# A change to a kernel

A Trainium2 kernel in Tile for eight cores. Each change is traced through the code before it is run; then its result is given, and at the end why.

## The reference

~~~python
import numpy as np
import jax
import jax.numpy as jnp
def _softmax(x, axis=-1):
    return jax.nn.softmax(x, axis=axis)
def _gelu(x):
    return jax.nn.gelu(x, approximate=True)
def _silu(x):
    return jax.nn.silu(x)
def _sigmoid(x):
    return jax.nn.sigmoid(x)
def _layernorm(x, axis=-1, eps=1e-05):
    m = jnp.mean(x, axis=axis, keepdims=True)
    v = jnp.var(x, axis=axis, keepdims=True)
    return (x - m) / jnp.sqrt(v + eps)
def _scatter_add(tgt, idx, src, axis=0):
    return tgt.at[idx].add(src)
def _segment_sum(src, seg, n):
    return jax.ops.segment_sum(src, seg, n)
kernel_name = 'mk_adj_preln_d1_adj_r2_1bc152'
def setup_float32(seed: int=0):
    np.random.seed(seed)
    _w = jnp.asarray
    def _rec_inputs():
        import jax
        import jax.numpy as jnp
        _gk = jax.random.key(0)
        x = -0.0002928 + 1 * jax.random.normal(jax.random.fold_in(_gk, 1), (4096, 256), jnp.float32)
        _w = (1.0 + jnp.arange(4096, dtype=jnp.float32)) ** (-0.5)
        _w = _w / _w.mean()
        _pij = jnp.clip(0.00195312 * _w[:, None] * _w[None, :], 0.0, 1.0)
        _a = jax.random.uniform(jax.random.fold_in(_gk, 2), (4096, 4096)) < _pij
        _a = jnp.logical_or(_a, jnp.swapaxes(_a, -1, -2))
        _a = jnp.logical_or(_a, jnp.eye(4096, dtype=bool))
        _af = _a.astype(jnp.float32)
        _af = _af * jax.random.uniform(jax.random.fold_in(_gk, 3), (4096, 4096), jnp.float32, 0.05, 5.41998)
        adj = _af
        return (x, adj)
    x, adj = _rec_inputs()
    def _L0_gnn_setup():
        import jax, jax.numpy as jnp
        import numpy as np
        N = 4096
        D = 256
        key = jax.random.key(0)
        ks = jax.random.split(key, 6)
        s = 1.0 / np.sqrt(D)
        return {'x': jax.random.normal(ks[0], (N, D), jnp.float32), 'spatial_encoding': jax.random.normal(ks[1], (N, N), jnp.float32), 'edge_encoding': jax.random.normal(ks[2], (N, N), jnp.float32), 'Wq': jax.random.normal(ks[3], (D, D), jnp.float32) * s, 'bq': jnp.zeros((D,), jnp.float32), 'Wk': jax.random.normal(ks[4], (D, D), jnp.float32) * s, 'bk': jnp.zeros((D,), jnp.float32), 'Wv': jax.random.normal(ks[5], (D, D), jnp.float32) * s, 'bv': jnp.zeros((D,), jnp.float32)}
    _L0_gnn_all = _L0_gnn_setup()
    _L0_gnn_in = {k: v for k, v in _L0_gnn_all.items() if k in ('Wq', 'bq', 'Wk', 'bk', 'Wv', 'bv')}
    del _L0_gnn_all
    return {'x': x, 'adj': adj, 'L0_gnn_Wq': _L0_gnn_in['Wq'], 'L0_gnn_bq': _L0_gnn_in['bq'], 'L0_gnn_Wk': _L0_gnn_in['Wk'], 'L0_gnn_bk': _L0_gnn_in['bk'], 'L0_gnn_Wv': _L0_gnn_in['Wv'], 'L0_gnn_bv': _L0_gnn_in['bv']}
def reference_float32(x, adj, L0_gnn_Wq, L0_gnn_bq, L0_gnn_Wk, L0_gnn_bk, L0_gnn_Wv, L0_gnn_bv):
    import jax
    import jax.numpy as jnp
    def _L0_gnn_ref(x, spatial_encoding, edge_encoding, Wq, bq, Wk, bk, Wv, bv):
        import jax, jax.numpy as jnp
        import numpy as np
        N = 4096
        D = 256
        q = x @ Wq.T + bq
        k = x @ Wk.T + bk
        v = x @ Wv.T + bv
        scale = 1.0 / jnp.sqrt(jnp.asarray(q.shape[-1], q.dtype))
        a = q @ k.T * scale + spatial_encoding + edge_encoding
        attn = jax.nn.softmax(a, axis=-1)
        return attn @ v
    h = jnp.maximum(_layernorm(x, axis=-1), 0.0)
    x = x + _L0_gnn_ref(h, adj, adj, L0_gnn_Wq, L0_gnn_bq, L0_gnn_Wk, L0_gnn_bk, L0_gnn_Wv, L0_gnn_bv)
    return x
_drawn_inputs = setup_float32
def setup_float32(seed=0):
    import zlib
    import numpy as np
    out = dict(_drawn_inputs(seed))
    spreads = {'L0_gnn_bq': (0.0, 0.71), 'L0_gnn_bk': (0.0, 0.8), 'L0_gnn_bv': (0.0, 0.1)}
    factors = {}
    for name, (base, spread) in spreads.items():
        noise = np.random.default_rng([zlib.crc32(name.encode()), seed]).standard_normal(out[name].shape)
        drawn = base * np.exp(spread * noise) if base else spread * noise
        out[name] = jnp.asarray(drawn.astype(out[name].dtype))
    for name, factor in factors.items():
        out[name] = (out[name] * factor).astype(out[name].dtype)
    return out
def setup_inputs():
    return {k: jnp.asarray(v).astype(jnp.bfloat16) for k, v in setup_float32(0).items()}
def reference(**inputs):
    out = reference_float32(**{k: v.astype(jnp.float32) for k, v in inputs.items()})
    return jax.tree.map(lambda v: v.astype(jnp.bfloat16), out)
~~~

## The kernel

This version passes the check below.

~~~python
import concourse.bass as bass
from concourse import mybir
from concourse.masks import make_identity
F32 = mybir.dt.float32
BF16 = mybir.dt.bfloat16
U32 = mybir.dt.uint32
ALU = mybir.AluOpType
ACTF = mybir.ActivationFunctionType
AX = mybir.AxisListType
ENG = mybir.EngineType
GROUPS = [list(range(8))]
def input_shard_spec():
    return {}
def kernel(tc, ins, outs):
    nc = tc.nc
    x, adj = ins["x"], ins["adj"]
    Wq, bq, Wk = ins["L0_gnn_Wq"], ins["L0_gnn_bq"], ins["L0_gnn_Wk"]
    Wv, bv = ins["L0_gnn_Wv"], ins["L0_gnn_bv"]
    out = outs[0]
    pid_sp = nc.sync.partition_id()
    def after(one, other):
        tc.add_manual_dep(
            one.ins, other.ins.name,
            mybir.DependencyInfo(mybir.DependencyClass.Sync, mybir.DependencyReason.DATA), reason="dma order",
        )
    with (
        tc.tile_pool(name="const", bufs=1) as cp,
        tc.tile_pool(name="work", bufs=3) as wp,
        tc.tile_pool(name="psS", bufs=3, space=bass.MemoryType.PSUM) as psS,
        tc.tile_pool(name="psO", bufs=1, space=bass.MemoryType.PSUM) as psO,
        tc.tile_pool(name="psM", bufs=1, space=bass.MemoryType.PSUM) as psM,
        tc.manual_schedule(engines={ENG.PE, ENG.Activation, ENG.DVE, ENG.SP}),
    ):
        def big(name):
            return psS.tile([128, 1024], F32, name=name, tag="s")
        def small(name, shape=(128, 4), dt=F32):
            return psM.tile(list(shape), dt, name=name, tag="m")
        wq_sb = cp.tile([128, 2, 256], BF16, name="wq_sb")
        wk_sb = cp.tile([128, 2, 256], BF16, name="wk_sb")
        nc.scalar.dma_start(out=wq_sb[:], in_=Wq[:, :].rearrange("(h p) d -> p h d", p=128))
        nc.scalar.dma_start(out=wk_sb[:], in_=Wk[:, :].rearrange("(h p) d -> p h d", p=128))
        pid_act = nc.scalar.partition_id()
        xq = cp.tile([128, 2, 2, 256], BF16, name="xq")
        xv = x[:, :].rearrange("(a r b i p) d -> b a i r (p d)", a=4, r=8, b=2, i=32, p=2)
        for b in range(2):
            eng, pid = (nc.sync, pid_sp) if b == 0 else (nc.scalar, pid_act)
            eng.dma_start(
                out=xq[:, b].rearrange("q p d -> q (p d)"),
                in_=xv[b][:, :, bass.ds(pid, 1), :].rearrange("a i r e -> a i (r e)"),
            )
        adj_sb = [cp.tile([128, 4, 1024], BF16, name=f"adj{m}") for m in range(4)]
        av = adj[:, :].rearrange("(m r t j) (a k) -> m t a j r k", m=4, r=8, t=4, j=32, a=4)
        def load_adj(m, t, eng=nc.sync, pid=pid_sp):
            return eng.dma_start(
                out=adj_sb[m][:, t, :],
                in_=av[m, t][:, :, bass.ds(pid, 1), :].rearrange("a j r k -> a j (r k)"),
            )
        wv_sb = cp.tile([128, 2, 256], BF16, name="wv_sb")
        brow = cp.tile([1, 256], BF16, name="brow")
        bvb = cp.tile([128, 256], BF16, name="bvb")
        bvb3 = cp.tile([128, 128], BF16, name="bvb3")
        for t in range(3):
            load_adj(0, t)
        nc.gpsimd.dma_start(out=wv_sb[:], in_=Wv[:, :].rearrange("(h p) d -> p h d", p=128))
        nc.gpsimd.dma_start(out=brow[:], in_=bq[:].rearrange("(o d) -> o d", o=1))
        load_adj(0, 3, nc.gpsimd, nc.gpsimd.partition_id())
        eps = cp.tile([128, 1], F32, name="eps")
        nc.vector.memset(eps[:], 1e-5)
        ones = cp.tile([1, 8], BF16, name="ones")
        nc.vector.memset(ones[:], 1.0)
        junk = cp.tile([128, 2], F32, name="junk")
        nc.scalar.activation(out=junk[:, 0:1], in_=eps[:], func=ACTF.Abs_reciprocal_sqrt)
        zeros = cp.tile([128, 512], BF16, name="zeros")
        nc.vector.memset(zeros[:], 0.0)
        warm = psO.tile([128, 512], F32, name="warm", tag="O")
        def keep_busy(n, cols=512):
            for _ in range(n):
                nc.tensor.matmul(warm[:, 0:cols], lhsT=zeros[:, 0:128], rhs=zeros[:, 0:cols], start=True, stop=True)
        keep_busy(9)
        mr = cp.tile([128, 32], BF16, name="mr")
        nc.gpsimd.memset(mr[:], 0.0)
        ident = cp.tile([128, 128], BF16, name="ident")
        make_identity(nc, ident[:])
        m2i = cp.tile([128, 4], BF16, name="m2i")
        nc.gpsimd.tensor_scalar(out=m2i[:], in0=ident[:, 0:4], scalar1=-2.0, scalar2=None, op0=ALU.mult)
        V_own = cp.tile([128, 4, 2, 129], BF16, name="V_own")
        nc.gpsimd.memset(V_own[:, :, :, 128:129], 1.0)
        def unit(m, h):
            return 2 * max(m - 1, 0) + h
        xr = cp.tile([128, 256], BF16, name="xr")
        xr3 = cp.tile([128, 6, 128], BF16, name="xr3")
        hT_own = cp.tile([128, 2, 2, 128, 2], BF16, name="hT_own")
        sts, mvs, rss, hns = [], [], [], []
        for b in range(2):
            sts.append(wp.tile([128, 2, 6], F32, name="st", tag="st", bufs=2))
            mvs.append(wp.tile([128, 2, 2], F32, name="mv", tag="mv", bufs=2))
            rss.append(wp.tile([128, 2], F32, name="rs", tag="rs", bufs=2))
            hns.append(wp.tile([128, 2, 256], BF16, name="hn", tag="hn", bufs=2))
        def ln_stats(b, p):
            nc.vector.bn_stats(out=sts[b][:, p, :], in_=xq[:, b, p, :])
        def ln_std(b):
            for p in range(2):
                nc.vector.bn_aggr(out=mvs[b][:, p, :], in_=sts[b][:, p, :])
            nc.scalar.activation(
                out=rss[b][:], in_=mvs[b][:, :, 1], func=ACTF.Abs_reciprocal_sqrt, bias=eps[:], scale=1.0
            )
        def ln_scale(b):
            for p in range(2):
                nc.vector.tensor_scalar(
                    out=hns[b][:, p, :], in0=xq[:, b, p, :], scalar1=mvs[b][:, p, 0:1], scalar2=rss[b][:, p : p + 1],
                    op0=ALU.subtract, op1=ALU.mult,
                )
        def ln_flip(b, p):
            hps = psS.tile([128, 2, 128], BF16, name="hps", tag="s")
            for dh in range(2):
                nc.tensor.transpose(hps[:, dh, :], hns[b][:, p, 128 * dh : 128 * dh + 128], ident[:])
            return nc.scalar.activation(out=hT_own[:, b, :, :, p], in_=hps[:], func=ACTF.Relu)
        bqc = cp.tile([128, 2], BF16, name="bqc")
        bp = cp.tile([128, 2], F32, name="bp")
        ln_stats(0, 0)
        ln_stats(0, 1)
        ln_std(0)
        ln_scale(0)
        ln_stats(1, 0)
        ln_stats(1, 1)
        ln_flip(0, 0)
        ln_flip(0, 1)
        ln_std(1)
        ln_scale(1)
        A = cp.tile([128, 2, 256], BF16, name="A")
        aps = big("aps")
        for mh in range(2):
            for kh in range(2):
                nc.tensor.matmul(
                    aps[:, 256 * mh : 256 * mh + 256], lhsT=wq_sb[:, kh, 128 * mh : 128 * mh + 128],
                    rhs=wk_sb[:, kh, :], start=(kh == 0), stop=(kh == 1),
                )
        bps = small("bps")
        for h in range(2):
            nc.tensor.matmul(
                bps[:, h : h + 1], lhsT=brow[:, 128 * h : 128 * h + 128], rhs=ones[:, 0:1], start=True, stop=True
            )
        nc.scalar.copy(out=A[:].rearrange("d h e -> d (h e)"), in_=aps[:, 0:512])
        keep_busy(3)
        ln_flip(1, 0)
        last_relu = ln_flip(1, 1)
        wvT = cp.tile([128, 2, 256], BF16, name="wvT")
        wps = psS.tile([128, 2, 256], BF16, name="wps", tag="s")
        for vh in range(2):
            for dh in range(2):
                nc.tensor.transpose(
                    wps[:, dh, 128 * vh : 128 * vh + 128], wv_sb[:, vh, 128 * dh : 128 * dh + 128], ident[:]
                )
        nc.scalar.copy(out=wvT[:], in_=wps[:])
        nc.scalar.activation(out=junk[:, 1:2], in_=rss[1][:, 0:1], func=ACTF.Exp)
        nc.vector.tensor_copy(out=bqc[:], in_=bps[:, 0:2])
        bps2 = small("bps2")
        for eh in range(2):
            for kh in range(2):
                nc.tensor.matmul(
                    bps2[:, eh : eh + 1], lhsT=wk_sb[:, kh, 128 * eh : 128 * eh + 128], rhs=bqc[:, kh : kh + 1],
                    start=(kh == 0), stop=(kh == 1),
                )
        nc.vector.tensor_copy(out=bp[:], in_=bps2[:, 0:2])
        qp = cp.tile([128, 2, 2, 128, 2], BF16, name="qp")
        def q_proj(b):
            qps = big("qps")
            for eh in range(2):
                for dh in range(2):
                    nc.tensor.matmul(
                        qps[:, 256 * eh : 256 * eh + 256], lhsT=A[:, dh, 128 * eh : 128 * eh + 128],
                        rhs=hT_own[:, b, dh].rearrange("d c p -> d (c p)"), start=(dh == 0), stop=(dh == 1),
                    )
            for eh in range(2):
                nc.vector.tensor_scalar(
                    out=qp[:, eh, b].rearrange("e c p -> e (c p)"), in0=qps[:, 256 * eh : 256 * eh + 256],
                    scalar1=bp[:, eh : eh + 1], scalar2=1.0 / 32.0, op0=ALU.add, op1=ALU.mult,
                )
        q_proj(0)
        q_proj(1)
        vps = big("vps")
        for b in range(2):
            for p in range(2):
                for dh in range(2):
                    nc.tensor.matmul(
                        vps[:, 512 * b + 256 * p : 512 * b + 256 * p + 256], lhsT=hT_own[:, b, dh, :, p],
                        rhs=wvT[:, dh, :], start=(dh == 0), stop=(dh == 1),
                    )
        nc.scalar.copy(out=V_own[:, :, :, 0:128], in_=vps[:].rearrange("q (m c v) -> q m c v", m=4, c=2))
        hT = cp.tile([128, 8, 2, 2, 4, 64], BF16, name="hT")
        V = cp.tile([128, 8, 4, 2, 129], BF16, name="V")
        xb = cp.tile([128, 256], F32, name="xb")
        xb3 = cp.tile([128, 6, 128], F32, name="xb3")
        Stile, mxs, Sbs, Ps, PTs, Os = {}, {}, {}, {}, {}, {}
        mps, nps, nm = {}, {}, {}
        def open_group(m):
            if m not in mxs:
                mxs[m] = wp.tile([128, 3, 4], BF16, name="mx", tag="mx", bufs=4)
        def open_sb(m, t):
            if (m, t) not in Sbs:
                Sbs[m, t] = wp.tile([128, 1024], F32, name="sb", tag="sb", bufs=9)
        def qk_bank(m, t, S, rhs, dhs=range(2)):
            c0 = 32 * m + 16 * (t % 2)
            for dh in dhs:
                for a in range(4):
                    nc.tensor.matmul(
                        S[32 * a : 32 * a + 32, :],
                        lhsT=qp[:, dh, t // 2, c0 : c0 + 16, :].rearrange("e c p -> e (c p)"), rhs=rhs(dh, a),
                        start=(dh == 0), stop=(dh == 1), tile_position=(0, 32 * a),
                    )
        pairs = [[(2, 0)], [(3, 0)], [(0, 1), (1, 1)], [(2, 1)], [(3, 1)]]
        banks = {}
        def half_bank(t, b):
            if (t, b) not in banks:
                pair = [p for p in pairs if (t, b) in p]
                if pair:
                    S = big("S2")
                    for i, key in enumerate(pair[0]):
                        banks[key] = S[:, 512 * i : 512 * i + 512]
                elif t == 0:
                    banks[t, b] = psO.tile([128, 512], F32, name="S0", tag="O")[:]
                else:
                    banks[t, b] = small("S1", (128, 512))[:]
            return banks[t, b]
        def qk_half(m, t, b, dhs=range(2)):
            qk_bank(m, t, half_bank(t, b), lambda dh, a: hT[:, :, b, dh, a, :], dhs)
        def add_half(m, t, b):
            open_group(m)
            open_sb(m, t)
            return nc.vector.tensor_tensor_reduce(
                out=Sbs[m, t][:].rearrange("q (r b c) -> q r b c", r=8, b=2)[:, :, b, :],
                in0=banks[t, b].rearrange("q (r c) -> q r c", r=8),
                in1=adj_sb[m][:, t, :].rearrange("q (r b c) -> q r b c", r=8, b=2)[:, :, b, :],
                scale=1.0, scalar=-3.0e38, op0=ALU.add, op1=ALU.max, accum_out=mxs[m][:, 1 + b, t : t + 1],
            )
        def join_halves(m, t0, t1):
            return nc.vector.tensor_tensor(
                out=mxs[m][:, 0, t0:t1], in0=mxs[m][:, 1, t0:t1], in1=mxs[m][:, 2, t0:t1], op=ALU.max
            )
        def qk(m, t):
            Stile[m, t] = big("S")
            for h in range(2):
                qk_bank(
                    m, t, Stile[m, t][:, 512 * h : 512 * h + 512], lambda dh, a: hT[:, 4 * h : 4 * h + 4, :, dh, a, :]
                )
        def add(m, t):
            open_group(m)
            open_sb(m, t)
            nc.vector.tensor_tensor_reduce(
                out=Sbs[m, t][:], in0=Stile[m, t][:], in1=adj_sb[m][:, t, :],
                scale=1.0, scalar=-3.0e38, op0=ALU.add, op1=ALU.max, accum_out=mxs[m][:, 0, t : t + 1],
            )
        def mx_flip(m, t0, t1):
            mps[m, t0] = small("mps", (4, 128))
            nc.tensor.matmul(
                mps[m, t0][0 : t1 - t0], lhsT=mxs[m][:, 0, t0:t1], rhs=ident[:], start=True, stop=True,
                tile_position=(0, 0),
            )
        def mx_fold(m, t0, t1):
            n = t1 - t0
            nc.vector.tensor_reduce(
                out=mr[0:n], in_=mps[m, t0][0:n].rearrange("t (a j) -> t j a", a=4), axis=AX.X, op=ALU.max
            )
        def mx_back(m, t0, t1):
            n = t1 - t0
            nps[m, t0] = small("nps")
            for a in range(4):
                nc.tensor.matmul(
                    nps[m, t0][32 * a : 32 * a + 32, 0:n], lhsT=mr[:], rhs=m2i[:, 0:n],
                    start=True, stop=True, tile_position=(0, 32 * a),
                )
        def mx_out(m, t0, t1):
            nm[m] = nm.get(m) or wp.tile([128, 4], F32, name="nm", tag="nm", bufs=4)
            nc.scalar.copy(out=nm[m][:, t0:t1], in_=nps[m, t0][:, 0 : t1 - t0])
        def expo(m, t):
            Ps[m, t] = wp.tile([128, 1024], BF16, name="P", tag="P", bufs=6)
            nc.scalar.activation(
                out=Ps[m, t][:], in_=Sbs[m, t][:], func=ACTF.Exp, bias=nm[m][:, t : t + 1], scale=2.0
            )
        def flip(m, t):
            if m not in PTs:
                PTs[m] = cp.tile([128, 16, 4, 32], U32, name=f"PT{m}")
            nc.vector.transpose(
                out=PTs[m][:, :, t, :], in_=Ps[m, t][:].bitcast(U32).rearrange("q (b i) -> q b i", i=32)
            )
        def values(m, ks):
            PTb = PTs[m][:].bitcast(BF16).rearrange("k b t (j p) -> k b t j p", p=2)
            if m not in Os:
                Os[m] = psO.tile([128, 2, 129], F32, name="O", tag="O")
            for k in ks:
                b, r, p = k // 16, (k // 2) % 8, k % 2
                for t in range(4):
                    nc.tensor.matmul(
                        Os[m][32 * t : 32 * t + 32].rearrange("q c v -> q (c v)"), lhsT=PTb[:, 2 * r + b, t, :, p],
                        rhs=V[:, r, 2 * b + p].rearrange("k c v -> k (c v)"),
                        start=(k == 0), stop=(k == 31), tile_position=(0, 32 * t),
                    )
        def values_half(m, h, ks):
            PTb = PTs[m][:].bitcast(BF16).rearrange("k b t (j p) -> k b (t j) p", p=2)
            if (m, h) not in Os:
                pool, tag = (psO, "O") if m == 0 or (m, h) == (2, 0) else (psS, "s")
                Os[m, h] = pool.tile([128, 129], F32, name="Oh", tag=tag)
            for k in ks:
                b, r, p = k // 16, (k // 2) % 8, k % 2
                for c in range(2):
                    nc.tensor.matmul(
                        Os[m, h][64 * c : 64 * c + 64, :], lhsT=PTb[:, 2 * r + b, 64 * h : 64 * h + 64, p],
                        rhs=V[:, r, 2 * b + p, c, :], start=(k == 0), stop=(k == 31), tile_position=(0, 64 * c),
                    )
        every = cp.tile([128, 8, 256], BF16, name="every")
        ob = cp.tile([128, 256], BF16, name="ob")
        ri = cp.tile([128, 7], F32, name="ri")
        every3 = cp.tile([64, 6, 8, 256], BF16, name="every3")
        ob3 = cp.tile([128, 6, 128], BF16, name="ob3")
        def recip(m):
            nc.vector.reciprocal(out=ri[:, 6:7], in_=Os[m][:, 0, 128:129])
        def norm(m):
            ot = wp.tile([128, 256], F32, name="ot", tag="ot", bufs=2)
            nc.scalar.activation(
                out=ot[:].rearrange("q (c v) -> q c v", c=2), in_=Os[m][:, :, 0:128], func=ACTF.Copy, scale=ri[:, 6:7]
            )
            nc.gpsimd.tensor_tensor(out=ob[:], in0=ot[:], in1=xb[:], op=ALU.add)
        def recip_half(m, h):
            u = unit(m, h)
            nc.vector.reciprocal(out=ri[:, u : u + 1], in_=Os[m, h][:, 128:129])
        def norm_half_act(m, h):
            u = unit(m, h)
            ot = wp.tile([128, 128], F32, name="oth", tag="oth", bufs=2)
            nc.scalar.activation(out=ot[:], in_=Os[m, h][:, 0:128], func=ACTF.Copy, scale=ri[:, u : u + 1])
            nc.gpsimd.tensor_tensor(out=ob3[:, u, :], in0=ot[:], in1=xb3[:, u, :], op=ALU.add)
        def norm_half(m, h):
            u = unit(m, h)
            recip_half(m, h)
            return nc.vector.scalar_tensor_tensor(
                out=ob3[:, u, :], in0=Os[m, h][:, 0:128], scalar=ri[:, u : u + 1], in1=xb3[:, u, :],
                op0=ALU.mult, op1=ALU.add,
            )
        with tc.collective(replica_groups=GROUPS, shared_outs=[hT[:], V[:]], sems=5) as cc:
            s = cc.sems
            n, trig = [], []
            for k, (b, d0, d1) in enumerate([(0, 0, 2), (1, 0, 1), (1, 1, 2)]):
                n.append(cc.remote_dma_broadcast_einops(
                    hT[:, :, b, d0:d1].rearrange("d r h a c -> d r (h a c)"),
                    hT_own[:, b, d0:d1].rearrange("d h c p -> d (h c p)"),
                    remote_sem=s[k], repeat="R p f -> S p R f",
                ))
                trig.append(cc.last_trigger)
                cc.wait_inc(s[k], n[k], acquire=[hT[:, :, b, d0:d1]])
            for t in range(4):
                load_adj(1, t) if t else after(load_adj(1, t), last_relu)
            qk_half(0, 0, 0)
            qk_half(0, 2, 0)
            add_half(0, 0, 0)
            qk_half(0, 1, 0)
            v_gate = add_half(0, 2, 0)
            for b in range(2):
                n.append(cc.remote_dma_broadcast_einops(
                    V[:, :, 2 * b : 2 * b + 2].rearrange("d r m c v -> d r (m c v)"),
                    V_own[:, 2 * b : 2 * b + 2].rearrange("d m c v -> d (m c v)"),
                    remote_sem=s[3 + b], repeat="R p f -> S p R f",
                ))
                trig.append(cc.last_trigger)
                after(trig[-1], v_gate)
            qk_half(0, 3, 0)
            add_half(0, 1, 0)
            qk_half(0, 3, 1, [0])
            qk_half(0, 0, 1, [0])
            add_half(0, 3, 0)
            qk_half(0, 1, 1, [0])
            qk_half(0, 3, 1, [1])
            qk_half(0, 1, 1, [1])
            add_half(0, 3, 1)
            qk_half(0, 0, 1, [1])
            qk_half(0, 2, 1, [0])
            qk_half(0, 2, 1, [1])
            add_half(0, 1, 1)
            qk(1, 2)
            add_half(0, 0, 1)
            add_half(0, 2, 1)
            qk(1, 1)
            adj_gate = join_halves(0, 0, 4)
            after(load_adj(2, 0), adj_gate)
            for t in range(1, 4):
                load_adj(2, t)
            nc.sync.dma_start(
                out=xr[:],
                in_=x[1024:2048, :].rearrange("(r q) d -> q r d", r=8)[:, bass.ds(pid_sp, 1), :].rearrange(
                    "q r d -> q (r d)"
                ),
            )
            nc.sync.dma_start(out=bvb[:], in_=bv[:].rearrange("(o d) -> o d", o=1).to_broadcast([128, 256]))
            for t in range(4):
                load_adj(3, t)
            for m in (0, 2, 3):
                for c in range(2):
                    nc.sync.dma_start(
                        out=xr3[64 * c : 64 * c + 64, unit(m, 0) : unit(m, 0) + 2],
                        in_=x[1024 * m : 1024 * m + 1024, :].rearrange(
                            "(r h q) (c d) -> c q r h d", r=8, h=2, c=2
                        )[c][:, bass.ds(pid_sp, 1)].rearrange("q r h d -> q (r h) d"),
                    )
            nc.sync.dma_start(
                out=bvb3[:], in_=bv[:].rearrange("(c o d) -> c o d", c=2, o=1).to_broadcast([2, 64, 128])
            )
            for b in range(2):
                cc.wait_inc(s[3 + b], n[3 + b], acquire=[V[:, :, 2 * b : 2 * b + 2]])
        xb_add = nc.gpsimd.tensor_tensor(
            out=xb[:], in0=xr[:], in1=bvb[:], op=ALU.add
        )
        after(xb_add, trig[4])
        xb3_add = nc.gpsimd.tensor_tensor(
            out=xb3[:], in0=xr3[:], in1=bvb3[:].unsqueeze(1).to_broadcast([128, 6, 128]), op=ALU.add
        )
        after(xb3_add, trig[4])
        with tc.collective(replica_groups=GROUPS, shared_outs=[every[:], every3[:]], sems=7) as cc:
            def send(m):
                n = cc.remote_dma_broadcast_einops(every[:], ob[:], remote_sem=cc.sems[6], repeat="R p f -> S p R f")
                cc.wait_inc(cc.sems[6], n, acquire=[every[:]])
            def send_half(m, h):
                n, u = 0, unit(m, h)
                for c in range(2):
                    n += cc.remote_dma_broadcast_einops(
                        every3[:, u, :, 128 * c : 128 * c + 128], ob3[64 * c : 64 * c + 64, u, :],
                        remote_sem=cc.sems[u], repeat="R p f -> S p R f",
                    )
                cc.wait_inc(cc.sems[u], n, acquire=[every3[:, u]])
            add(1, 2)
            mx_flip(0, 0, 4)
            qk(1, 0)
            mx_fold(0, 0, 4)
            add(1, 1)
            mx_back(0, 0, 4)
            qk(1, 3)
            mx_out(0, 0, 4)
            expo(0, 1)
            add(1, 0)
            qk(2, 0)
            expo(0, 2)
            add(1, 3)
            qk(2, 1)
            expo(0, 0)
            flip(0, 1)
            qk(2, 3)
            expo(0, 3)
            flip(0, 0)
            mx_flip(1, 0, 4)
            flip(0, 2)
            values_half(0, 0, range(0, 8))
            flip(0, 3)
            values_half(0, 0, range(8, 16))
            mx_fold(1, 0, 4)
            values_half(0, 0, range(16, 24))
            add(2, 0)
            values_half(0, 0, range(24, 32))
            mx_back(1, 0, 4)
            recip_half(0, 0)
            qk(2, 2)
            add(2, 1)
            norm_half_act(0, 0)
            send_half(0, 0)
            mx_out(1, 0, 4)
            expo(1, 2)
            values_half(0, 1, range(0, 8))
            add(2, 3)
            values_half(0, 1, range(8, 16))
            expo(1, 1)
            values_half(0, 1, range(16, 24))
            add(2, 2)
            values_half(0, 1, range(24, 32))
            expo(1, 3)
            qk(3, 0)
            flip(1, 1)
            expo(1, 0)
            flip(1, 3)
            mx_flip(2, 0, 4)
            qk(3, 1)
            recip_half(0, 1)
            mx_fold(2, 0, 4)
            flip(1, 2)
            flip(1, 0)
            mx_back(2, 0, 4)
            qk(3, 3)
            mx_out(2, 0, 4)
            norm_half_act(0, 1)
            send_half(0, 1)
            expo(2, 3)
            add(3, 0)
            values(1, range(0, 4))
            expo(2, 2)
            values(1, range(4, 8))
            add(3, 1)
            values(1, range(8, 12))
            expo(2, 0)
            values(1, range(12, 16))
            flip(2, 2)
            values(1, range(16, 20))
            flip(2, 3)
            expo(2, 1)
            mx_flip(3, 0, 2)
            qk(3, 2)
            mx_fold(3, 0, 2)
            add(3, 3)
            mx_back(3, 0, 2)
            values_half(2, 1, range(0, 8))
            mx_out(3, 0, 2)
            expo(3, 1)
            add(3, 2)
            values_half(2, 1, range(8, 16))
            values(1, range(20, 24))
            expo(3, 0)
            flip(2, 1)
            mx_flip(3, 2, 4)
            values(1, range(24, 28))
            mx_fold(3, 2, 4)
            values(1, range(28, 32))
            mx_back(3, 2, 4)
            values_half(2, 1, range(16, 24))
            recip(1)
            flip(2, 0)
            norm(1)
            send(1)
            values_half(2, 1, range(24, 32))
            mx_out(3, 2, 4)
            flip(3, 0)
            expo(3, 3)
            values_half(2, 0, range(0, 8))
            flip(3, 1)
            values_half(2, 0, range(8, 16))
            expo(3, 2)
            flip(3, 3)
            values_half(2, 0, range(16, 32))
            norm_half(2, 1)
            send_half(2, 1)
            values_half(3, 0, range(0, 8))
            norm_half(2, 0)
            send_half(2, 0)
            values_half(3, 0, range(8, 16))
            flip(3, 2)
            values_half(3, 0, range(16, 32))
            values_half(3, 1, range(0, 8))
            norm_half(3, 0)
            send_half(3, 0)
            values_half(3, 1, range(8, 32))
            last_norm = norm_half(3, 1)
            send_half(3, 1)
            for m, h in ((0, 0), (0, 1), (1, None), (2, 1), (2, 0), (3, 0), (3, 1)):
                if h is None:
                    nc.sync.dma_start(
                        out=out[1024 * m : 1024 * m + 1024, :].rearrange("(r q) d -> q r d", r=8), in_=every[:]
                    )
                    continue
                store = nc.sync.dma_start(
                    out=out[1024 * m : 1024 * m + 1024, :].rearrange("(r h q) d -> h q r d", r=8, h=2)[h],
                    in_=every3[:, unit(m, h)],
                )
                if (m, h) in ((2, 0), (3, 0)):
                    after(store, last_norm)
~~~

## The check

Each version is built for the chip and then run in the instruction-level simulator with its race detector on. The run must end, and the outputs must be finite and agree with the reference within bounds. A version can fail by a data race, a semaphore race, a deadlock, NaN or inf, wrong values, a read of memory that it has not written, or a refusal by the build. The simulator fills memory that was never written with NaN and refuses most reads of bytes that still belong to an earlier tile. Tile gives a tile its slot at its first write; tiles of one tag take their slots in the order in which the code first writes them, while other ready work may be reordered; a deadlock over slots is found when the kernel is built.

## Change 1, to the kernel above

~~~diff
--- before.py
+++ after.py
@@ -250,6 +250,29 @@
                 out=Sbs[m, t][:], in0=Stile[m, t][:], in1=adj_sb[m][:, t, :],
                 scale=1.0, scalar=-3.0e38, op0=ALU.add, op1=ALU.max, accum_out=mxs[m][:, 0, t : t + 1],
             )
+        Scs, Shs = {}, {}
+        def copy_out(m, t):
+            open_group(m)
+            open_sb(m, t)
+            k = 2 * (len(Scs) % 2)
+            Scs[m, t] = adj_sb[0][:, k : k + 2, :].rearrange("q t k -> q (t k)").bitcast(F32)
+            nc.scalar.copy(out=Scs[m, t], in_=Stile[m, t][:])
+        def sum16(m, t):
+            Shs[m, t] = wp.tile([128, 1024], BF16, name="sh", tag="sh", bufs=2)
+            nc.gpsimd.tensor_tensor(out=Shs[m, t][:], in0=Scs[m, t], in1=adj_sb[m][:, t, :], op=ALU.add)
+        def sum32(m, t):
+            nc.gpsimd.tensor_tensor(out=Sbs[m, t][:], in0=Scs[m, t], in1=adj_sb[m][:, t, :], op=ALU.add)
+        def max16(m, t):
+            nc.vector.tensor_scalar(
+                out=Shs[m, t][:], in0=Shs[m, t][:], scalar1=0.0, scalar2=-3.0e38, op0=ALU.add, op1=ALU.max,
+                accum_out=mxs[m][:, 0, t : t + 1],
+            )
+        def bias_whole():
+            nc.gpsimd.tensor_tensor(out=xb[:], in0=xr[:], in1=bvb[:], op=ALU.add)
+        def bias_halves():
+            nc.gpsimd.tensor_tensor(
+                out=xb3[:], in0=xr3[:], in1=bvb3[:].unsqueeze(1).to_broadcast([128, 6, 128]), op=ALU.add
+            )
         def mx_flip(m, t0, t1):
             mps[m, t0] = small("mps", (4, 128))
             nc.tensor.matmul(
@@ -314,20 +337,24 @@
         ob3 = cp.tile([128, 6, 128], BF16, name="ob3")
         def recip(m):
             nc.vector.reciprocal(out=ri[:, 6:7], in_=Os[m][:, 0, 128:129])
+        ots = {}
         def norm(m):
-            ot = wp.tile([128, 256], F32, name="ot", tag="ot", bufs=2)
+            ot = ots[m] = wp.tile([128, 256], F32, name="ot", tag="ot", bufs=2)
             nc.scalar.activation(
                 out=ot[:].rearrange("q (c v) -> q c v", c=2), in_=Os[m][:, :, 0:128], func=ACTF.Copy, scale=ri[:, 6:7]
             )
-            nc.gpsimd.tensor_tensor(out=ob[:], in0=ot[:], in1=xb[:], op=ALU.add)
+        def resid(m):
+            nc.gpsimd.tensor_tensor(out=ob[:], in0=ots[m][:], in1=xb[:], op=ALU.add)
         def recip_half(m, h):
             u = unit(m, h)
             nc.vector.reciprocal(out=ri[:, u : u + 1], in_=Os[m, h][:, 128:129])
         def norm_half_act(m, h):
             u = unit(m, h)
-            ot = wp.tile([128, 128], F32, name="oth", tag="oth", bufs=2)
+            ot = ots[m, h] = wp.tile([128, 128], F32, name="oth", tag="oth", bufs=2)
             nc.scalar.activation(out=ot[:], in_=Os[m, h][:, 0:128], func=ACTF.Copy, scale=ri[:, u : u + 1])
-            nc.gpsimd.tensor_tensor(out=ob3[:, u, :], in0=ot[:], in1=xb3[:, u, :], op=ALU.add)
+        def resid_half(m, h):
+            u = unit(m, h)
+            nc.gpsimd.tensor_tensor(out=ob3[:, u, :], in0=ots[m, h][:], in1=xb3[:, u, :], op=ALU.add)
         def norm_half(m, h):
             u = unit(m, h)
             recip_half(m, h)
@@ -350,8 +377,7 @@
                 load_adj(1, t) if t else after(load_adj(1, t), last_relu)
             qk_half(0, 0, 0)
             qk_half(0, 2, 0)
-            add_half(0, 0, 0)
-            qk_half(0, 1, 0)
+            qk_half(0, 3, 0)
             v_gate = add_half(0, 2, 0)
             for b in range(2):
                 n.append(cc.remote_dma_broadcast_einops(
@@ -361,23 +387,26 @@
                 ))
                 trig.append(cc.last_trigger)
                 after(trig[-1], v_gate)
-            qk_half(0, 3, 0)
+            qk_half(0, 1, 0)
+            add_half(0, 3, 0)
+            qk_half(0, 2, 1, [0])
+            qk_half(0, 3, 1, [0])
+            add_half(0, 0, 0)
+            qk_half(0, 0, 1, [0])
+            qk_half(0, 2, 1, [1])
+            qk_half(0, 3, 1, [1])
+            add_half(0, 2, 1)
+            qk_half(0, 1, 1, [0])
+            qk_half(0, 1, 1, [1])
+            qk_half(0, 0, 1, [1])
+            add_half(0, 3, 1)
+            qk(2, 0)
+            add_half(0, 1, 1)
+            add_half(0, 0, 1)
+            qk(1, 2)
+            copy_out(2, 0)
             add_half(0, 1, 0)
-            qk_half(0, 3, 1, [0])
-            qk_half(0, 0, 1, [0])
-            add_half(0, 3, 0)
-            qk_half(0, 1, 1, [0])
-            qk_half(0, 3, 1, [1])
-            qk_half(0, 1, 1, [1])
-            add_half(0, 3, 1)
-            qk_half(0, 0, 1, [1])
-            qk_half(0, 2, 1, [0])
-            qk_half(0, 2, 1, [1])
-            add_half(0, 1, 1)
-            qk(1, 2)
-            add_half(0, 0, 1)
-            add_half(0, 2, 1)
-            qk(1, 1)
+            qk(1, 3)
             adj_gate = join_halves(0, 0, 4)
             after(load_adj(2, 0), adj_gate)
             for t in range(1, 4):
@@ -404,14 +433,6 @@
             )
             for b in range(2):
                 cc.wait_inc(s[3 + b], n[3 + b], acquire=[V[:, :, 2 * b : 2 * b + 2]])
-        xb_add = nc.gpsimd.tensor_tensor(
-            out=xb[:], in0=xr[:], in1=bvb[:], op=ALU.add
-        )
-        after(xb_add, trig[4])
-        xb3_add = nc.gpsimd.tensor_tensor(
-            out=xb3[:], in0=xr3[:], in1=bvb3[:].unsqueeze(1).to_broadcast([128, 6, 128]), op=ALU.add
-        )
-        after(xb3_add, trig[4])
         with tc.collective(replica_groups=GROUPS, shared_outs=[every[:], every3[:]], sems=7) as cc:
             def send(m):
                 n = cc.remote_dma_broadcast_einops(every[:], ob[:], remote_sem=cc.sems[6], repeat="R p f -> S p R f")
@@ -426,117 +447,126 @@
                 cc.wait_inc(cc.sems[u], n, acquire=[every3[:, u]])
             add(1, 2)
             mx_flip(0, 0, 4)
+            qk(1, 1)
+            mx_fold(0, 0, 4)
+            add(1, 3)
+            mx_back(0, 0, 4)
             qk(1, 0)
-            mx_fold(0, 0, 4)
-            add(1, 1)
-            mx_back(0, 0, 4)
-            qk(1, 3)
             mx_out(0, 0, 4)
             expo(0, 1)
+            add(1, 1)
+            qk(3, 0)
+            expo(0, 0)
             add(1, 0)
-            qk(2, 0)
+            qk(2, 2)
             expo(0, 2)
-            add(1, 3)
+            flip(0, 0)
             qk(2, 1)
-            expo(0, 0)
             flip(0, 1)
-            qk(2, 3)
             expo(0, 3)
-            flip(0, 0)
+            flip(0, 2)
             mx_flip(1, 0, 4)
-            flip(0, 2)
             values_half(0, 0, range(0, 8))
+            copy_out(3, 0)
             flip(0, 3)
+            sum16(2, 0)
             values_half(0, 0, range(8, 16))
             mx_fold(1, 0, 4)
             values_half(0, 0, range(16, 24))
-            add(2, 0)
+            add(2, 1)
             values_half(0, 0, range(24, 32))
             mx_back(1, 0, 4)
+            qk(2, 3)
             recip_half(0, 0)
-            qk(2, 2)
-            add(2, 1)
+            add(2, 2)
+            sum32(2, 0)
             norm_half_act(0, 0)
-            send_half(0, 0)
             mx_out(1, 0, 4)
-            expo(1, 2)
+            expo(1, 0)
             values_half(0, 1, range(0, 8))
             add(2, 3)
             values_half(0, 1, range(8, 16))
-            expo(1, 1)
+            expo(1, 3)
             values_half(0, 1, range(16, 24))
-            add(2, 2)
+            sum16(3, 0)
+            max16(2, 0)
             values_half(0, 1, range(24, 32))
-            expo(1, 3)
-            qk(3, 0)
-            flip(1, 1)
-            expo(1, 0)
+            expo(1, 2)
             flip(1, 3)
             mx_flip(2, 0, 4)
             qk(3, 1)
+            mx_fold(2, 0, 4)
+            flip(1, 0)
+            expo(1, 1)
+            bias_whole()
             recip_half(0, 1)
-            mx_fold(2, 0, 4)
-            flip(1, 2)
-            flip(1, 0)
             mx_back(2, 0, 4)
-            qk(3, 3)
+            qk(3, 2)
+            max16(3, 0)
             mx_out(2, 0, 4)
             norm_half_act(0, 1)
+            flip(1, 1)
+            expo(2, 3)
+            bias_halves()
+            qk(3, 3)
+            flip(1, 2)
+            expo(2, 0)
+            flip(2, 3)
+            values(1, range(0, 4))
+            add(3, 1)
+            values(1, range(4, 8))
+            resid_half(0, 0)
+            send_half(0, 0)
+            expo(2, 2)
+            values(1, range(8, 12))
+            resid_half(0, 1)
             send_half(0, 1)
-            expo(2, 3)
-            add(3, 0)
-            values(1, range(0, 4))
-            expo(2, 2)
-            values(1, range(4, 8))
-            add(3, 1)
-            values(1, range(8, 12))
-            expo(2, 0)
+            add(3, 3)
+            sum32(3, 0)
             values(1, range(12, 16))
+            expo(2, 1)
+            values(1, range(16, 20))
+            mx_flip(3, 0, 2)
             flip(2, 2)
-            values(1, range(16, 20))
-            flip(2, 3)
-            expo(2, 1)
-            mx_flip(3, 0, 2)
-            qk(3, 2)
+            values(1, range(20, 28))
             mx_fold(3, 0, 2)
-            add(3, 3)
+            add(3, 2)
             mx_back(3, 0, 2)
             values_half(2, 1, range(0, 8))
             mx_out(3, 0, 2)
             expo(3, 1)
-            add(3, 2)
             values_half(2, 1, range(8, 16))
-            values(1, range(20, 24))
-            expo(3, 0)
             flip(2, 1)
             mx_flip(3, 2, 4)
-            values(1, range(24, 28))
+            values(1, range(28, 32))
+            expo(3, 0)
             mx_fold(3, 2, 4)
-            values(1, range(28, 32))
+            flip(2, 0)
             mx_back(3, 2, 4)
             values_half(2, 1, range(16, 24))
             recip(1)
-            flip(2, 0)
+            mx_out(3, 2, 4)
+            values_half(2, 1, range(24, 32))
+            flip(3, 0)
             norm(1)
-            send(1)
-            values_half(2, 1, range(24, 32))
-            mx_out(3, 2, 4)
-            flip(3, 0)
             expo(3, 3)
             values_half(2, 0, range(0, 8))
+            resid(1)
+            send(1)
             flip(3, 1)
             values_half(2, 0, range(8, 16))
-            expo(3, 2)
-            flip(3, 3)
-            values_half(2, 0, range(16, 32))
             norm_half(2, 1)
             send_half(2, 1)
+            expo(3, 2)
+            values_half(2, 0, range(16, 32))
             values_half(3, 0, range(0, 8))
             norm_half(2, 0)
             send_half(2, 0)
             values_half(3, 0, range(8, 16))
+            flip(3, 3)
+            values_half(3, 0, range(16, 24))
             flip(3, 2)
-            values_half(3, 0, range(16, 32))
+            values_half(3, 0, range(24, 32))
             values_half(3, 1, range(0, 8))
             norm_half(3, 0)
             send_half(3, 0)
~~~

### Trace

1. Hunks in order.
 - Helpers: `copy_out` (ACT, PSUM `Stile` into an fp32 view of `adj_sb[0]`), `sum16` and `sum32` (Pool), `max16` (DVE), `bias_whole` and `bias_halves`; new tag "sh" with 2 slots of 2048 bytes.
 - `norm` and `norm_half_act` split; the Pool part becomes `resid` and `resid_half`, through `ots`.
 - First collective: the `qk_half`/`add_half` order changes. `qk(2, 0)`, `copy_out(2, 0)` and `qk(1, 3)` come in, and `qk(1, 1)` moves out.
 - `xb_add` and `xb3_add` and their two `after(..., trig[4])` edges are removed.
 - Second collective: new order. Tiles (2,0) and (3,0) take the route `copy_out`, `sum16`, `max16`, `sum32`.

2. Shape and place of the new scratch. `k = 2 * (len(Scs) % 2)` is evaluated before the new entry is stored, so the first call has `len(Scs)` = 0 and k = 0, and the second has k = 2. Hence `copy_out(2, 0)` writes `adj_sb[0][:, 0:2, :]`: 2 x 1024 bf16 = 4096 bytes = 1024 fp32, matching the [128, 1024] source. `copy_out(3, 0)` writes t = 2 and 3. The ACT read of PSUM and write of SBUF are legal.

3. Are all reads of `adj_sb[0]` t = 0 and 1 finished when the first copy is written? The printed order of the relevant calls is: `add_half(0, 2, 0)`, `add_half(0, 3, 0)`, `add_half(0, 0, 0)`, `add_half(0, 2, 1)`, `add_half(0, 3, 1)`, `add_half(0, 1, 1)`, `add_half(0, 0, 1)`, `qk(1, 2)`, `copy_out(2, 0)`, `add_half(0, 1, 0)`. The last is a kept context line and stands after the copy. It reads `in1=adj_sb[m][:, t, :]...[:, :, b, :]` with m = 0, t = 1, b = 0, which lies inside the 0:2 range just overwritten. Nothing reloads `adj_sb[0]`; the later loads go to m = 2 and 3.

4. Could that read still see the adjacency? Dependencies follow the code order: the copy is a later writer than the other adds, and `add_half(0, 1, 0)` is a later reader of the copy's bytes. It is therefore ordered behind the ACT copy and reads its data. This is no race and no cycle: the copy needs only `qk(2, 0)` and the earlier DVE reads, and DVE then waits for ACT. The bytes are written, and they belong to the same tile. The read is legal but holds the wrong contents on every schedule.

5. What values appear? The t = 1 half of `adj_sb[0]` now holds fp32 words 512 to 1023 of the scores for (2,0). Read as bf16, odd elements are the upper halves of scores, and even elements are the low 16 mantissa bits. For b = 0 the read covers 8 x 64 = 512 elements per partition, 256 of them low halves, or 32768 over 128 partitions. A low half is inf or NaN as bf16 when its eight exponent bits are all ones. The scores are fp32 sums of 256 products, so those bits are close to uniform, and about 32768/256 = 128 elements are non-finite. Many others reach magnitudes of 1e30 and above.

6. Does that reach an output? `Sbs[0, 1]` takes the sum. `mxs[0][:, 2 or 1, 1]` may take a huge or infinite maximum, `nm` is -2 times it, and `expo(0, 1)` evaluates exp(2x + bias). A NaN in x gives NaN: the Trainium skill's ScalarE page gives exp of NaN as NaN, and inf minus inf is also NaN. `flip(0, 1)` carries it into `PTs[0]`, the matmuls spread it over a row, and the result goes through `norm_half_act(0, ...)` into `every3` and `out`. A non-finite value exists already in the DVE output.

7. Could a build failure come sooner through psS? The three slots by first write are: (2,0) half, (3,0) half, (2,1) half, (3,1) half, pair (0,1)/(1,1), `qk(2, 0)`, `qk(1, 2)`, `qk(1, 3)`.
 - The fourth needs `add_half(0, 2, 0)`, the fifth `add_half(0, 3, 0)`, the sixth `add_half(0, 2, 1)`, the seventh `add_half(0, 3, 1)`, and the eighth both pair adds. All are issued before.
 - Then `qk(1, 1)` needs `copy_out(2, 0)`, `qk(1, 0)` needs `add(1, 2)`, `qk(3, 0)` needs `add(1, 3)`, `qk(2, 2)` needs `add(1, 1)`, `qk(2, 1)` needs `add(1, 0)`, and `qk(2, 3)` needs `copy_out(3, 0)`. All are earlier in the code.
 - `qk(3, 1)`, `qk(3, 2)` and `qk(3, 3)` follow `add(2, 1)`, `add(2, 2)` and `add(2, 3)`. There is no cycle.

8. psO runs S0, Oh(0,0), Oh(0,1), O(1), Oh(2,0); each follows the previous reader, `norm(1)` preceding `values_half(2, 0, ...)`. In psM, S1 is released by `add_half(0, 1, 0)` before `mx_flip(0, 0, 4)`. Tag "sb" has 9 slots: the tenth write, `add(2, 2)`, follows `expo(0, 1)`, and later ones follow later `expo` calls. No deadlock there.

9. Space, in bytes per partition with 32-byte padding. The const pool is 151488. The work pool is st 128, mv 64, rs 64, hn 2048, mx 128, sb 36864, nm 128, P 12288, ot 2048, oth 1024 and sh 4096, which makes 58880. The total is 210368, against about 208 KiB usable by the Trainium skill's SBUF page. It fits by about 2500.

10. Other new accesses. Pool operands (`Scs`, `adj_sb`, `Shs`, `Sbs`, `ots`, `xb`) are all SBUF, so Pool never touches PSUM. `Shs[2, 0]` is written by `sum16` before `max16`. `bias_whole` and `bias_halves` precede every `resid` and `norm_half`. The removed `trig[4]` edges only delayed Pool adds, and the reads of `xr` and `bvb` keep their DMA dependencies. `copy_out(3, 0)` lands on t = 2 and 3 after all `add_half(0, 2, ...)` and `add_half(0, 3, ...)`, so the second slot is sound.

11. Weighing. The one fault found is certain on every schedule: `copy_out(2, 0)` destroys adjacency that `add_half(0, 1, 0)` still needs. Because fp32 low halves are reinterpreted as bf16, non-finite values are expected before any comparison with the reference. Finite wrong values are the alternative only if every such pattern were missed, which the count of about 128 makes implausible. The forecast is NaN or inf.

Verdict before the run: it produces NaN or inf (chance of passing: 3 in 100).

### Result

The version produced NaN or inf.

~~~text
concourse.bass_interp.WorkerFailure: Worker process crashed during simulation: 1 (exit code 1), 2 (exit code 1), 3 (exit code 1), 4 (exit code 1), 6 (exit code 1), 7 (exit code 1), 8 (exit code 1)
Worker 1 raised bass_rust.NonfiniteError: adj0_122 has 123 nan elements, 0.18768310546875%
(The other workers' errors are in this exception's `raised`, and on stderr.)
~~~

## Trying a fix

Step 3 found it: `adj0_122` is `adj_sb[0]`, and 123 NaN at 0.18768310546875% means 65536 elements, the 128 x 512 that `add_half(0, 1, 0)` reads. The first copy should take t = 2 and 3, whose readers all precede it, and the second t = 0 and 1.

~~~diff
--- before.py
+++ after.py
@@ -255,5 +255,5 @@
             open_group(m)
             open_sb(m, t)
-            k = 2 * (len(Scs) % 2)
+            k = 2 - 2 * (len(Scs) % 2)
             Scs[m, t] = adj_sb[0][:, k : k + 2, :].rearrange("q t k -> q (t k)").bitcast(F32)
             nc.scalar.copy(out=Scs[m, t], in_=Stile[m, t][:])
~~~

All four half adds for t = 2 and 3 stand before `copy_out(2, 0)`, and `add_half(0, 1, 0)` stands before `copy_out(3, 0)`, so no adjacency is lost. The two scratch halves stay disjoint, the space total stays 210368, and no instruction moves. The remaining risk is a fault in the new Pool sums or `max16` that the NaN hid; their order was recounted and holds, so a pass is likely. Chance of passing: 87 in 100.

The patched version passed the check.

The pass confirms that the two scratch halves hold in the swapped order, and that the check finds no second fault behind the NaN; the patched version was not run on a chip. The patch cures the fault and gives up no part of the change. Another place to mend it is the call order: `add_half(0, 1, 0)` printed above `copy_out(2, 0)`; that order was not run.

## Why change 1 failed

The deciding rule is the code order: a reader written after a writer of the same bytes gets the new bytes. It comes from the tracking of each tile's accesses, which orders the late read behind the copy and does not restore what the copy overwrote.

The original passing kernel never rewrites `adj_sb[0]` after its loads, so there the place of `add_half(0, 1, 0)` among the half adds could not change the adjacency that it reads.

On a chip the run would be harmed too: the printed order adds score bits in place of adjacency, so tile (0, 1) is wrong whether or not anything checks for NaN.

The trace in hindsight. Step 3 decided it, and step 5 estimated about 128 non-finite elements, close to what worker 1 reported. Step 6 errs in "`mxs[0][:, 2 or 1, 1]`": with b = 0 the index `1 + b` is 1 only. The space total in step 9 recounts to 151488 + 58880 = 210368, leaving about 2500, and the patched version keeps it. The result settles that non-finite data is met before any comparison of outputs. The failing version was built and reached simulation, which bears out the absence of a slot deadlock in steps 7 and 8. How far the NaN would spread downstream, as step 6 describes, was not run. The pass of the patched version bears out step 10 for the remaining new accesses.

To carry over. When a change reuses an input tile as scratch, list every read that still needs the input, unchanged context lines included, and check that each stands before the first scratch write to its bytes, or after a fresh load of them. A reinterpreted dtype can turn a late read into NaN as well as wrong values.
